# A change to a kernel

A Trainium2 kernel in raw Bass. Each change is traced through the code before it is run; then its result is given, and at the end why.

## The inputs

From the reference program:

~~~python
kernel_name = 'mk_seq_preln_d2_jaxref_r8_2e0dbc'
~~~

The reference program's inputs, by name, type and shape:

~~~text
L0_attn_x: float32 [4, 1024, 128]
L0_attn_Wq: float32 [128, 128]
L0_attn_bq: float32 [128]
L0_attn_Wk: float32 [128, 128]
L0_attn_bk: float32 [128]
L0_attn_Wv: float32 [128, 128]
L0_attn_bv: float32 [128]
L0_attn_Wo: float32 [128, 128]
L0_attn_bo: float32 [128]
L0_ffn_Wr: float32 [128, 8]
L0_ffn_br: float32 [8]
L0_ffn_W1: float32 [8, 128, 128]
L0_ffn_b1: float32 [8, 128]
L0_ffn_W2: float32 [8, 128, 128]
L0_ffn_b2: float32 [8, 128]
L1_attn_Wq: float32 [128, 128]
L1_attn_Wk: float32 [128, 128]
L1_ffn_weight: float32 [128, 128]
L1_ffn_disha: float32 [64, 128]
~~~

## The kernel

This version passes the check below. Parts that the changes do not touch are left out, as marked.

~~~python
from collections import deque
from contextlib import ExitStack
import numpy as np
import concourse.bass as bass
from concourse import mybir
F32 = mybir.dt.float32
BF16 = mybir.dt.bfloat16
U32 = mybir.dt.uint32
ALU = mybir.AluOpType
ACT = mybir.ActivationFunctionType
AX = mybir.AxisListType
P = 128
B, S, D = 4, 1024, 128
H, HD = 16, 8
E, CAP = 8, B * S // 8
TILES = B * S // P
CH = 4
CW = CH * P
CHUNKS = TILES // CH
EPS = 1e-5
GH = 4
NG = B * H // GH
KB = S // P
QC = S // CW
NPROD = 6
Q_PART = (0, 1, 2, 0, 1, 0)
K_PART = (0, 0, 0, 1, 1, 2)
BIASROWS, MAXROWS = 6, 2
AROWS = NPROD * HD + BIASROWS
SROWS = AROWS + MAXROWS
FILL = -3.0e38
NOWHERE = 1 << 20
XG, X1, GATE, ROW = 0, D, 2 * D, 2 * D + 1
# ... lines 34 to 37 left out
def constants():
# ... lines 39 to 53 left out
    after = np.stack([np.where(k > r + 64 * a, FILL, 0.0) for a in range(2)], 1)
    ahead = np.stack([np.where(r + 64 * a > k, FILL, 0.0) for a in range(2)], 1)
    at = np.arange(P) % 32
# ... lines 57 to 76 left out
        last = CH * (c + 1)
# ... lines 78 to 92 left out
UNITS = attention_units()
NU = len(UNITS)
FIRST = [min(u for u in range(NU) if UNITS[u][0] == s) for s in range(QC)]
LAST = [max(u for u in range(NU) if UNITS[u][0] == s) for s in range(QC)]
DIAG = [u for u in range(NU) if UNITS[u][5]]
MAXUNITS = max_units()
NM = len(MAXUNITS)
NM_SLOT = [sum(1 for m in MAXUNITS if m[0] <= slot) for slot in range(QC)]
PAIR, NEAR, FAR, BOTH = ((0, (0,)), (1, (0,))), ((0, (1,)),), ((1, (1,)),), ((0, (0, 1)), (1, (0, 1)))
RING = 3
# ... lines 103 to 113 stand in the diff
              "reciprocals": ("dve", 960), "divide": ("pool", 1250), "bias": ("pool", 1200)}
def exp_items(u):
    return [(u, BOTH)] if 2 * UNITS[u][4] <= CW else [(u, PAIR), (u, NEAR), (u, FAR)]
# ... lines 117 to 123 left out
def plan():
    SEM, DRAIN, COPY, CUT, HOP, MASK = 60, 170, 260, 500, 2600, 660
    s_todo = deque((n, *item) for n in range(NG) for u in range(NU) for item in exp_items(u))
    a_todo = deque((n, k) for n in range(NG) for k in range(NM))
# ... lines 128 to 134 left out
    order, exps_end, turn_use, ring_turn = [], {}, {}, {}
    while s_todo or a_todo or v_todo or t_todo:
# ... lines 137 to 168 left out
        start, _, kind = min((max(pe, w[0]) if max(pe, w[0]) > pe + 300 else pe, w[1], w[2]) for w in ways)
# ... lines 170 to 201 left out
        elif kind == "V":
# ... lines 203 to 214 left out
            b = (n - H // GH - 1) // (H // GH)
            tick = (n - H // GH - 1) % (H // GH) * NU + u
            for name in EARLY_AT.get(tick, []) if 0 <= b < EARLY else []:
                order.append(("E", n, name, b, int(name in EARLY_AT.get(tick - 1, []))))
# ... lines 219 to 224 stand in the diff
                order.append(("E", n, name, 0, c, (head, held[head], turn)))
                pe = max(pe, ring_free[head]) + RING_TIME[name][0] + 2 * DRAIN
                act = max(act, pe + SEM) + RING_TIME[name][1]
# ... lines 228 to 250 left out
def build(nc, x, Wq, bq, Wk, bk, Wv, bv, Wo, bo, Wr, br, W1, b1, W2, b2, W1q, W1k, Wf, disha, consts, out):
    ctx = ExitStack()
    with ctx:
        def sb(name, shape, dt=F32):
            return ctx.enter_context(nc.sbuf_tensor(name, shape, dt))
        def sem(name):
            return ctx.enter_context(nc.semaphore(name))
        bank2 = [ctx.enter_context(nc.psum_tensor(f"bank2_{i}", [P, 2 * CW], F32)) for i in range(2)]
        ring = ctx.enter_context(nc.psum_tensor("ring", [P, RING * CW], F32))
        sums = ctx.enter_context(nc.psum_tensor("sums", [P, CW], F32))
        half = [bank2[0][:, 0:CW], bank2[0][:, CW:2 * CW], bank2[1][:, 0:CW], bank2[1][:, CW:2 * CW]]
        b0, b1_, b2_ = (ring[:, CW * i:CW * i + CW] for i in range(RING))
        b3 = sums[:, :]
        q_dram = nc.dram_tensor("q_rows", (NG, 2, 2, NPROD, HD, S), BF16).ap()
        k_dram = nc.dram_tensor("k_rows", (NG, 2, 2, NPROD, HD, S), BF16).ap()
        o_dram = nc.dram_tensor("weighted_sums", (NG, GH, HD + 1, S), F32).ap()
        slots_dram = nc.dram_tensor("expert_rows", (E * CAP, ROW), F32).ap()
        x1_dram = nc.dram_tensor("x1_rows", (B * S, D), F32).ap()
        y_dram = nc.dram_tensor("expert_out", (E * CAP, D), F32).ap()
        rden_dram = nc.dram_tensor("reciprocals", (EARLY, H, S), F32).ap()
        ident = sb("ident", [P, P])
        identb = sb("identb", [P, P], BF16)
        masks = sb("masks", [P, 3, 2, P], BF16)
        half_pow = sb("half_pow", [P, TILES // 2])
# ... lines 275 to 277 left out
        rows = sb("rows", [P, TILES, ROW])
# ... lines 279 to 288 left out
        r = dict(
            xn2=part([TILES, D]), xt2=part([2, CW]), st=part([2, CW]), rdb=part([S]),
            stats2=part([TILES, 6]), mv2=part([TILES, 2]), ve2=part([TILES]), rs2=part([TILES]), nt2=part([3, TILES]),
            lg=part([TILES, E]), ex=part([TILES, E]), hot=part([TILES, E]), pos=part([TILES, E]), col=part([6, TILES]),
            gate=part([TILES]), slot=part([TILES], U32), hotb=part([TILES, E], BF16),
            seen=part([B, E]), more=part([E]), seenb=part([B, E], BF16))
        w = dict(
            wo=sb("wo", [P, D]), bob=sb("bob", [P, D]), wr=sb("wr", [P, E]), brb=sb("brb", [P, E]), rank=sb("rank", [P, E]),
# ... lines 297 to 299 left out
        centre, wrc, raw, counted = sb("centre", [P, P]), sb("wrc", [P, E]), sb("raw", [P, KB, E]), sb("counted", [P, KB, E])
        centre_ready, row_early = sem("centre_ready"), sem("row_early")
        ot = sb("sums_in", [P, B, S])
        den = sb("denominators", [P, B, P])
        wts_in, xb_ready, bob_in = sem("wts_in"), sem("xb_ready"), sem("bob_in")
        o_in = [sem(f"o_in{b}") for b in range(B)]
        late_in = [sem(f"late_in{c}") for c in range(QC)]
        rden_ready = sem("rden_ready")
        at_ready, x1_ready, x1_out, ve2_ready, pw2_ready, scales_ready = (
# ... lines 309 to 314 stand in the diff
            loads += [(w["wr"][:, :], Wr), (w["brb"][:, :], br.partition_broadcast(P)), (w["rank"][:, :], consts["c_rank"]),
                      (w["sel"][:, :, :].rearrange("p c m -> p (c m)"), consts["c_sel"]),
                      (w["incl"][:, :], consts["c_incl"].bitcast(BF16)), (w["ones"][:, :], consts["c_ones"].bitcast(BF16)),
# ... lines 318 to 323 left out
            for dst, src in loads:
                queue.dma_start(dst, src).then_inc(wts_in, 16)
# ... lines 326 to 341 left out
        xres_in, fill_in, slots_clear = sem("xres_in"), sem("fill_in"), sem("slots_clear")
# ... lines 343 to 357 left out
        def load_operands(sp, n):
# ... lines 359 to 361 left out
            for h in range(2):
                rows = slice(64 * h, 64 * h + HD * NPROD)
# ... lines 364 to 368 left out
        def place_counts(b, cols):
            hotb, seenb = r["hotb"][:, KB * b:KB * b + KB, :], r["seenb"]
            per = cols.rearrange("p (u e) -> p u e", e=E)
            nc.tensor.matmul(cols, w["incl"][:, :], hotb.rearrange("p u e -> p (u e)"), start=True, stop=False, skip_group_check=True)
            if b:
                nc.tensor.matmul(per, w["ones"][:, :], seenb[:, b:b + 1, :].to_broadcast([P, KB, E]), start=False, stop=False,
                                 skip_group_check=True)
            for u in range(KB - 1):
                last = nc.tensor.matmul(per[:, u + 1:KB, :], w["ones"][:, :], hotb[:, u:u + 1, :].to_broadcast([P, KB - 1 - u, E]),
                                        start=False, stop=u == KB - 2, skip_group_check=True)
            return last
        router = Router(nc, r, w, dict(chain=r_chain, ve2_ready=ve2_ready, lg_ready=lg_ready, hot_ready=hot_ready, ex_ready=ex_ready,
                                       slot_ready=slot_ready), rows)
        with att:
# ... lines 383 to 467 left out
                def link(ins):
                    chain[0] += 1
                    ins.then_inc(norm_in, 1)
                    dve.wait_ge(norm_in, chain[0])
                def moments(b):
                    dve.wait_ge(x_in[b], 16)
                    for i in range(KB):
                        last = nc.vector.bn_stats(stats[:, b, i, :], xn[:, KB * b + i, :])
                    link(last)
                    for i in range(KB):
                        last = nc.vector.bn_aggr(mv[:, b, i, :], stats[:, b, i, :])
                    link(last)
                    nc.vector.tensor_scalar_add(ve[:, b, :], mv[:, b, :, 1], EPS).then_inc(var_ready, 1)
                def scales(b):
                    dve.wait_ge(pow_ready, b + 1)
                    v, r = ve[:, b, :], rs[:, b, :]
                    link(nc.vector.scalar_tensor_tensor(nt[:, 0, :], v, -0.5, r, ALU.mult, ALU.mult))
                    link(nc.vector.tensor_tensor(nt[:, 1, :], nt[:, 0, :], r, ALU.mult))
                    link(nc.vector.scalar_tensor_tensor(r, nt[:, 1, :], 1.5, r, ALU.add, ALU.mult))
                    nc.vector.scalar_tensor_tensor(nm[:, b, :], mv[:, b, :, 0], -1.0, r,
                                                   ALU.mult, ALU.mult).then_inc(moments_ready, 1)
# ... lines 489 to 675 left out
            def _(pe):
# ... lines 677 to 680 left out
                def max_scores(n, k):
# ... lines 682 to 697 left out
                    for j, p in enumerate(pairs):
                        for h in range(2):
                            rows = slice(64 * h, 64 * h + AROWS)
# ... lines 701 to 713 left out
                def scores(n, u, heads, use):
# ... lines 715 to 721 left out
                    for bank, (h, pairs) in enumerate(heads, bank0):
                        rows = slice(64 * h, 64 * h + SROWS)
# ... lines 724 to 735 left out
                def weighted_sums(n, u):
# ... lines 737 to 743 left out
                        pe.wait_ge(o_ready, n * QC + slot)
                    for i in range(GH):
                        last = nc.tensor.matmul(psO[32 * i:32 * i + HD + 1, q0:q0 + w], v_all[:, n, kb, i, :],
# ... lines 747 to 755 stand in the diff
                        scores(n, *args)
                    elif kind == "V":
                        weighted_sums(n, *args)
                    elif kind == "E" and args[0] in RING_TIME:
                        name, b, c, (bank, free, _) = args
                        if name == "project" and c == 0:
# ... lines 762 to 764 left out
                        if name == "project":
                            pe.wait_ge(at_ready, QC * b + c + 1)
# ... lines 767 to 779 left out
                                last = nc.tensor.matmul(psS[:, bank, E * i:E * i + E], r["xt2"][:, c, P * i:P * i + P], wrc[:, :],
                                                        start=True, stop=True)
# ... lines 782 to 786 left out
            def _(dve):
                prepare_vector(dve)
                dve.wait_ge(hi_ready, 2 * CHUNKS)
                nc.vector.tensor_scalar_add(centre[:, :], ident[:, :], -1.0 / D).then_inc(centre_ready, 1)
                nc.vector.memset(psO, 0.0).then_inc(o_clear, 1)
                def maxima(n, k):
# ... lines 793 to 795 left out
                    dve.wait_ge(a_fill, n * NM + k + 1)
                    src = psA[(n * NM + k) % 2][:, :, 0:w * len(pairs)].rearrange("p h (j f) -> p h j f", f=w)
                    nc.vector.tensor_reduce(neg_max[:, n % 2, slot, kc, :, pairs[0]:pairs[-1] + 1, t % CH], src,
                                            AX.X, ALU.max, negate=True).then_inc(a_read, 1)
                    if k == NM_SLOT[0]:
                        dve.wait_ge(a_read, n * NM + NM_SLOT[0])
                        both = neg_max[:, n % 2, 0, :, :, :, :].rearrange("p k h j t -> p k h (j t)")
                        nc.vector.tensor_tensor(low_max[:, n % 2, :, :], both[:, 0], both[:, 1], ALU.min).then_inc(low_ready, 1)
# ... lines 804 to 812 stand in the diff
                        dve.wait_ge(x1_ready, args[2] + 1)
                        router.moments(dve, args[2])
                    elif kind == "E" and args[0] == "choose":
                        dve.wait_ge(wts_in, 16 * NLATER)
                        dve.wait_ge(ring_read, RING_TURN["logits", 1])
                        dve.wait_ge(scales_ready, 1)
                        router.scaled(dve, slice(0, KB), raw[:, :, :])
                        router.choose(dve, 0)
                    elif kind == "E" and args[0] == "place":
                        dve.wait_ge(ring_read, RING_TURN["counts", 0])
                        router.place(dve, 0, counted[:, :, :])
            @block.scalar
            def _(act):
                def exps(n, u, heads, use):
# ... lines 827 to 832 left out
                    src = psS[:, bank:bank + len(heads), 0:w * len(pairs)].rearrange("p k (j f) -> p k j f", f=w)
# ... lines 834 to 854 left out
                for kind, n, *args in ORDER:
# ... lines 856 to 859 left out
                    elif kind == "O":
                        sums_out(n, *args)
                    elif kind == "E" and args[0] in RING_TIME:
                        name, b, c, (bank, _, turn) = args
                        act.wait_ge(ring_fill, turn)
                        dst = {"project": r["st"][:, c, :], "centre": wrc[:, :], "turned": r["xt2"][:, c, :],
# ... lines 866 to 871 stand in the diff
            @block.gpsimd
            def _(pool):
                links = [0]
                def mask(n, u):
                    pool.wait_ge(ring_read, EXPS_END[n, u])
                    tri = probs[:, u % NPROBS, :, :, 0:P].rearrange("p h j q -> p (h j) q")
                    nc.gpsimd.affine_select(out=tri, in_=tri, compare_op=ALU.is_ge, fill=0.0, base=0,
                                            pattern=[[0, GH], [1, P]], channel_multiplier=-1).then_inc(masked, 1)
                def cut_maxima(n, slot):
                    if slot == 1:
                        pool.wait_ge(a_read, n * NM + NM_SLOT[slot])
# ... lines 883 to 893 left out
                def add_bias(b, c):
# ... lines 895 to 898 left out
                    x1 = rows[:, CH * k:CH * k + CH, X1:X1 + D]
                    nc.gpsimd.tensor_tensor(x1, x1, w["bob"][:, :].unsqueeze(1).to_broadcast([P, CH, D]),
                                            ALU.add).then_inc(xb_ready, 1)
                def divide(b, c):
# ... lines 903 to 906 left out
                def add_projected(c, turn):
                    pool.wait_ge(ring_read, turn)
                    pool.wait_ge(xb_ready, c + 1)
                    x1 = rows[:, CH * c:CH * c + CH, X1:X1 + D]
# ... lines 911 to 916 left out
                def scales_early():
# ... lines 918 to 924 left out
                    e_link(nc.gpsimd.tensor_tensor(u, r["mv2"][:, c, 0], root, ALU.mult))
                    nc.gpsimd.tensor_scalar(r["nt2"][:, 2, c], u, -1.0, None, ALU.mult).then_inc(scales_ready, 1)
                prepare_gpsimd(pool)
                for kind, n, *args in ORDER:
                    if kind == "M":
                        mask(n, *args)
                    elif kind == "F":
                        cut_maxima(n, *args)
                    elif kind == "E":
                        name, b, c = args[:3]
                        if name == "project":
                            add_projected(c, args[3][2])
# ... lines 937 to 942 stand in the diff
                            pool.wait_ge(slot_ready, 1)
                            nc.gpsimd.tensor_scalar(rows[:, c, XG:XG + D], rows[:, c, X1:X1 + D], r["nt2"][:, 0, c:c + 1],
                                                    r["nt2"][:, 1, c:c + 1], ALU.mult, ALU.add).then_inc(row_early, 1)
                        elif name == "send":
# ... lines 947 to 959 left out
        later_stages(nc, ctx, sb, sem, w, dict(
            rows=rows, ot=ot, den=den, ident=ident, half_pow=half_pow, banks=half + [b0, b1_, b2_, b3],
            wts_in=wts_in, o_in=o_in, late_in=late_in, o_out=o_out, centre=centre, wrc=wrc, load_denominators=load_denominators, load_last_sums=load_last_sums, xb_ready=xb_ready, rden_ready=rden_ready, n_later=NLATER,
            slots_clear=slots_clear, slots_dram=slots_dram, x1_dram=x1_dram, y_dram=y_dram, router=router, place_counts=place_counts,
            at_ready=at_ready, x1_ready=x1_ready, x1_out=x1_out, ve2_ready=ve2_ready, pw2_ready=pw2_ready, scales_ready=scales_ready,
            lg_ready=lg_ready, ex_ready=ex_ready, hot_ready=hot_ready, slot_ready=slot_ready, row_ready=row_ready,
            scattered=scattered), r, out)
def list_schedule(items, hop, soon, trials):
    for i, (_, _, _, after) in items.items():
# ... lines 969 to 971 left out
    for i, (_, _, _, after) in items.items():
# ... lines 973 to 981 left out
    def ordered(key):
# ... lines 983 to 986 left out
        order = []
# ... lines 988 to 1006 left out
    def length(order):
        total = 0.0
        for slower in cases:
            free = dict(dve=0.0, act=0.0, pe=0.0, pool=0.0, lag=0.0)
            done = {}
            for i in order:
                engine, time, at, after = items[i]
# ... lines 1014 to 1022 left out
    for _ in range(trials):
# ... lines 1024 to 1026 left out
        order = ordered(moved)
# ... lines 1028 to 1031 left out
GROUPS = [(QC * b, QC * b + 1) for b in range(EARLY)] + [(k,) for k in range(QC * EARLY, CHUNKS)]
def route_plan():
    DEN_LANDED, SUMS_LANDED = 3500, 5500
    items = {("reciprocal", 0): ("dve", 960, DEN_LANDED, []), ("fold", 0): ("dve", 1000, 2000, []),
             ("fold", 1): ("pe", 1000, 0, [("fold", 0)]), ("fold", 2): ("dve", 500, 0, [("fold", 1)])}
    group = {k: g for g, ks in enumerate(GROUPS) for k in ks}
    K0 = QC * EARLY
    for k in range(CHUNKS):
# ... lines 1040 to 1050 left out
        items["take", k] = ("dve", 450, 0, [("logits", k), ("scales", group[k])])
    for g, ks in enumerate(GROUPS):
        items["power", g] = ("pool", 250 + 780 * len(ks), 0, [("moments", ks[-1])])
        items["scales", g] = ("dve", 800, 0, [("power", g)])
    for r in range(B):
        items["choose", r] = ("dve", 2100, 0, [("take", QC * r + QC - 1)])
# ... lines 1057 to 1071 stand in the diff
        after[:] = [a for a in after if a in items]
    return list_schedule(items, 150, 300, 1500)
ROUTE_ORDER = route_plan()
class Router:
    def __init__(self, nc, r, w, sems, rows):
        self.nc, self.r, self.w, self.sems, self.rows, self.links = nc, r, w, sems, rows, 0
    def link(self, dve, ins):
        self.links += 1
        ins.then_inc(self.sems["chain"], 1)
        dve.wait_ge(self.sems["chain"], self.links)
    def moments(self, dve, k):
        nc, r, rows = self.nc, self.r, self.rows
        for u in range(CH * k, CH * k + CH):
            last = nc.vector.bn_stats(r["stats2"][:, u, :], rows[:, u, X1:X1 + D])
        self.link(dve, last)
        for u in range(CH * k, CH * k + CH):
            last = nc.vector.bn_aggr(r["mv2"][:, u, :], r["stats2"][:, u, :])
# ... lines 1089 to 1094 stand in the diff
        n = c.stop - c.start
        self.link(dve, nc.vector.tensor_tensor(lg, z, r["rs2"][:, c].unsqueeze(2).to_broadcast([P, n, E]), ALU.mult))
        self.link(dve, nc.vector.tensor_tensor(lg, lg, w["brb"][:, :].unsqueeze(1).to_broadcast([P, n, E]), ALU.add))
    def choose(self, dve, b):
        nc, r, w, sems = self.nc, self.r, self.w, self.sems
        c, n = slice(KB * b, KB * b + KB), KB
        lg, hot, col, hotb, seen, seenb, more = (r[k] for k in ("lg", "hot", "col", "hotb", "seen", "seenb", "more"))
        wide = lambda v: v.unsqueeze(2).to_broadcast([P, n, E])
        self.link(dve, nc.vector.tensor_reduce(col[:, 0, c], lg[:, c, :], AX.X, ALU.max))
        nc.vector.tensor_tensor(lg[:, c, :], lg[:, c, :], wide(col[:, 0, c]), ALU.subtract).then_inc(sems["lg_ready"], 1)
        dve.wait_ge(sems["lg_ready"], b + 1)
        self.link(dve, nc.vector.tensor_scalar(hot[:, c, :], lg[:, c, :], 0.0, None, ALU.is_equal))
        self.link(dve, nc.vector.tensor_tensor(hot[:, c, :], hot[:, c, :], w["rank"][:, :].unsqueeze(1).to_broadcast([P, n, E]), ALU.mult))
        self.link(dve, nc.vector.tensor_reduce(col[:, 1, c], hot[:, c, :], AX.X, ALU.max))
        self.link(dve, nc.vector.tensor_tensor(hot[:, c, :], hot[:, c, :], wide(col[:, 1, c]), ALU.is_equal))
        nc.vector.tensor_copy(hotb[:, c, :], hot[:, c, :]).then_inc(sems["hot_ready"], 1)
        if b < EARLY:
            by_expert = hot[:, c, :].rearrange("p u e -> p e u")
            if b == 0:
                self.link(dve, nc.vector.tensor_reduce(seen[:, 1, :], by_expert, AX.X, ALU.add))
            else:
                self.link(dve, nc.vector.tensor_reduce(more, by_expert, AX.X, ALU.add))
                self.link(dve, nc.vector.tensor_tensor(seen[:, b + 1, :], seen[:, b, :], more, ALU.add))
            self.link(dve, nc.vector.tensor_copy(seenb[:, b + 1, :], seen[:, b + 1, :]))
    def place(self, dve, b, counts):
        nc, r, sems = self.nc, self.r, self.sems
        c, n = slice(KB * b, KB * b + KB), KB
        hot, col, pos, gate, ex = (r[k] for k in ("hot", "col", "pos", "gate", "ex"))
        dve.wait_ge(sems["ex_ready"], b + 1)
        nc.vector.tensor_reduce(col[:, 2, c], ex[:, c, :], AX.X, ALU.add)
        self.link(dve, nc.vector.tensor_tensor(pos[:, c, :], counts, hot[:, c, :], ALU.mult))
        nc.vector.reciprocal(col[:, 3, c], col[:, 2, c])
        self.link(dve, nc.vector.tensor_reduce(col[:, 4, c], pos[:, c, :], AX.X, ALU.add))
        self.link(dve, nc.vector.tensor_scalar(col[:, 5, c], col[:, 4, c], float(CAP), None, ALU.is_lt))
        nc.vector.tensor_tensor(gate[:, c], col[:, 5, c], col[:, 3, c], ALU.mult)
        self.link(dve, nc.vector.tensor_scalar(col[:, 1, c], col[:, 1, c], -float(CAP), float(CAP * E + NOWHERE), ALU.mult, ALU.add))
        self.link(dve, nc.vector.tensor_tensor(col[:, 4, c], col[:, 4, c], col[:, 1, c], ALU.add))
        self.link(dve, nc.vector.scalar_tensor_tensor(col[:, 4, c], col[:, 5, c], -float(NOWHERE), col[:, 4, c], ALU.mult, ALU.add))
        nc.vector.tensor_copy(self.rows[:, c, GATE], gate[:, c])
        nc.vector.tensor_tensor(r["nt2"][:, 0, c], r["rs2"][:, c], gate[:, c], ALU.mult)
        nc.vector.tensor_tensor(r["nt2"][:, 1, c], r["nt2"][:, 2, c], gate[:, c], ALU.mult)
        nc.vector.tensor_copy(r["slot"][:, c], col[:, 4, c]).then_inc(sems["slot_ready"], 1)
# ... lines 1137 to 1146 left out
    items = {}
    for j in range(CHUNKS):
        for name, engine, time, after, held in STAGES:
# ... lines 1150 to 1154 left out
def later_stages(nc, ctx, sb, sem, w, shared, r, out):
    rows, ot, den, ident, half_pow, banks, slots_dram, x1_dram, y_dram = (
        shared[k] for k in ("rows", "ot", "den", "ident", "half_pow", "banks", "slots_dram", "x1_dram", "y_dram"))
    wts_in, o_in, xb_ready, rden_ready, n_later, slots_clear = (
        shared[k] for k in ("wts_in", "o_in", "xb_ready", "rden_ready", "n_later", "slots_clear"))
    wo, wr, brb, rank, sel, incl, ones = (w[k] for k in ("wo", "wr", "brb", "rank", "sel", "incl", "ones"))
# ... lines 1161 to 1165 left out
    centre, wrc = shared["centre"], shared["wrc"]
    at = sb("at", [P, 2, CW])
    xn2, xt2, mv2, ve2, rs2, nt2, lg, ex, gate, slot, pos = (
        r[k] for k in ("xn2", "xt2", "mv2", "ve2", "rs2", "nt2", "lg", "ex", "gate", "slot", "pos"))
    router, place_counts = shared["router"], shared["place_counts"]
# ... lines 1171 to 1186 left out
    rb_psum, proj_psum = (sem(n) for n in ("rb_psum", "proj_psum"))
    t2_psum, xt2_ready, base_psum, lg_psum, lg_taken, pos_psum, row_by_dve = (
        sem(n) for n in ("t2_psum", "xt2_ready", "base_psum", "lg_psum", "lg_taken", "pos_psum", "row_by_dve"))
    at_ready, x1_ready, x1_out, ve2_ready, pw2_ready, scales_ready = (
        shared[k] for k in ("at_ready", "x1_ready", "x1_out", "ve2_ready", "pw2_ready", "scales_ready"))
    lg_ready, ex_ready, hot_ready, slot_ready, row_ready, scattered = (
# ... lines 1193 to 1195 left out
        sem(n) for n in ("g_psum", "xgt_ready", "z_psum", "hid_ready", "y_psum", "yb_ready", "ye_ready", "y_out"))
    x2_in, y_in = ([sem(f"{n}{j}") for j in range(CHUNKS)] for n in ("x2_in", "y_in"))
    back_psum, back_ready = sem("back_psum"), sem("back_ready")
    fold_psum, fold_ready = sem("fold_psum"), sem("fold_ready")
# ... lines 1200 to 1204 left out
    res_out = [sem(f"res_out{i}") for i in range(2)]
    psG, psZ, psY = banks[0:2], banks[2:4], banks[4:6]
    psT3, psU, psS, psMix, psT4, psOut = banks[0], banks[1], banks[2], banks[3:5], banks[5], banks[6]
# ... lines 1208 to 1214 stand in the diff
        for slot in range(QC):
            sp.wait_ge(shared["o_out"][slot], 16 * GH * NG)
        shared["load_denominators"](sp, B - 1)
        shared["load_last_sums"](sp, 0)
        for k in range(CHUNKS):
            sp.wait_ge(x1_ready, k + 1)
            sp.dma_start(x1_dram[CW * k:CW * k + CW, :].rearrange("(u p) d -> p u d", p=P),
                         rows[:, CH * k:CH * k + CH, X1:X1 + D]).then_inc(x1_out, 16)
        sp.wait_ge(x1_out, 16 * CHUNKS)
        for j in range(CHUNKS):
            for q in range(B):
                src = x1_dram[S * q:S * q + S, :].rearrange("(u t) d -> t u d", t=32)
                sp.dma_start(x2[32 * q:32 * q + 32, CH * j:CH * j + CH, :], src[:, CH * j:CH * j + CH, :]).then_inc(x2_in[j], 16)
        sp.wait_ge(scattered, 16 * TILES)
# ... lines 1229 to 1242 left out
    def _(pool):
        def power(g):
# ... lines 1245 to 1283 left out
    def _(dve):
        chain = [0]
        def link(ins):
            chain[0] += 1
            ins.then_inc(v_chain, 1)
            dve.wait_ge(v_chain, chain[0])
        def divide(k):
            c = k - K0
            dve.wait_ge(rb_psum, c + 1)
# ... lines 1293 to 1300 stand in the diff
                dve.wait_ge(t2_psum, k - K1 + 1)
            nc.vector.tensor_tensor(x1, x1, psProj[k % 4].rearrange("p (i d) -> p i d", i=CH), ALU.add).then_inc(x1_ready, 1)
# ... lines 1303 to 1313 stand in the diff
            c = slice(CH * k, CH * k + CH)
            link(nc.vector.tensor_tensor(lg[:, c, :], psT2[k % 2][:, 0:CH * E].rearrange("p (u e) -> p u e", e=E),
                                         rs2[:, c].unsqueeze(2).to_broadcast([P, CH, E]), ALU.mult))
            nc.vector.tensor_tensor(lg[:, c, :], lg[:, c, :], brb[:, :].unsqueeze(1).to_broadcast([P, CH, E]), ALU.add).then_inc(lg_taken, 1)
        dve.wait_ge(wts_in, 16 * n_later)
        for name, i in ROUTE_ORDER:
            if name == "reciprocal":
                dve.wait_ge(o_in[EARLY], 16)
                nc.vector.reciprocal(den[:, EARLY, :], den[:, EARLY, :]).then_inc(rden_ready, 1)
# ... lines 1323 to 1326 left out
            elif name == "moments":
                dve.wait_ge(x1_ready, i + 1)
                router.moments(dve, i)
            elif name == "scales":
                scales(i)
            elif name == "take":
                take_logits(i)
            elif name == "choose":
# ... lines 1335 to 1341 stand in the diff
                nc.vector.tensor_copy(aqk[:, :], psFold[:, 0:P])
                nc.vector.tensor_copy(wot[:, :], psFold[:, 2 * P:3 * P])
                nc.vector.tensor_tensor(wft[:, :], psFold[:, P:2 * P], dis[:, :], ALU.add).then_inc(fold_ready, 1)
            elif name == "fold" and i == 2:
                dve.wait_ge(fold_psum, 2)
                nc.vector.tensor_copy(wfc[:, :], psFold[:, 0:P])
                nc.vector.tensor_copy(wow[:, :], psFold[:, P:P + E]).then_inc(fold_ready, 1)
            elif name == "gated_last":
                dve.wait_ge(slot_ready, B)
                for u in range(TILES - CH, TILES):
                    nc.vector.tensor_scalar(rows[:, u, XG:XG + D], rows[:, u, X1:X1 + D], nt2[:, 0, u:u + 1], nt2[:, 1, u:u + 1],
                                            ALU.mult, ALU.add).then_inc(row_by_dve, 1)
        dve.wait_ge(back_psum, 1)
        nc.vector.tensor_copy(back[:, :], psBack[:, 0:TILES]).then_inc(back_ready, 1)
# ... lines 1356 to 1365 left out
        def moments(z, j):
            c = range(CH * j, CH * j + CH)
            for u in c:
                last = nc.vector.bn_stats(stats[:, z, u, :], x2[:, u, :])
            link(last)
            for u in c:
                last = nc.vector.bn_aggr(mv[:, z, u, :], stats[:, z, u, :])
            link(last)
            t = slice(CH * j, CH * j + CH)
            nc.vector.tensor_scalar_add(ve[:, z, t], mv[:, z, t, 1], EPS).then_inc(ve_ready[z], 1)
# ... lines 1376 to 1388 left out
        def mix(j):
# ... lines 1390 to 1394 left out
            for i in range(CH):
                u = CH * j + i
                c0 = (i % 2) * (CW // 2)
# ... lines 1398 to 1427 left out
    def _(pe):
        pe.wait_ge(wts_in, 16 * n_later)
        def reciprocals(k):
# ... lines 1431 to 1433 left out
            else:
                pe.wait_ge(at_ready, k)
            for i in range(CH):
                last = nc.tensor.matmul(psRb[:, P * i:P * i + P], sel[:, CH * c + i, :], den[:, EARLY, :], start=True, stop=True)
            last.then_inc(rb_psum, 1)
# ... lines 1439 to 1447 stand in the diff
        def turned(k):
            if k < K0:
                pe.wait_ge(x1_ready, k + 1)
            else:
                pe.wait_ge(xb_ready, CHUNKS)
            if k - 2 >= K1:
                pe.wait_ge(lg_taken, k - 1 - K1)
# ... lines 1455 to 1457 left out
        def by_columns(k, stop):
            pe.wait_ge(xt2_ready, k - K1 + 1)
# ... lines 1460 to 1472 left out
        nc.tensor.transpose(psFold[:, 2 * P:3 * P], wo[:, :], ident[:, :]).then_inc(fold_psum, 1)
        for name, i in ROUTE_ORDER:
# ... lines 1475 to 1482 left out
            elif name == "logits":
                (by_columns(i, True) if i < K0 else by_sums(i)).then_inc(lg_psum, 1)
            elif name == "fold" and i == 1:
                pe.wait_ge(fold_ready, 1)
                nc.tensor.matmul(psFold[:, 0:P], centre[:, :], wft[:, :], start=True, stop=True)
# ... lines 1488 to 1495 stand in the diff
        for b in range(B):
            for q in range(B):
                last = nc.tensor.matmul(psBack[32 * b:32 * b + 32, 0:TILES].rearrange("p (w q) -> p w q", q=B)[:, :, q],
                                        ident[:, 32 * q:32 * q + 32], r["col"][:, 4, KB * b:KB * b + KB], start=True, stop=True,
# ... lines 1500 to 1504 left out
        pe.wait_ge(scattered, 16 * TILES)
        pe.wait_ge(lg_taken, CHUNKS - K1)
# ... lines 1507 to 1558 left out
        def mixed(j):
# ... lines 1560 to 1562 left out
            for i in range(CH):
                c0 = (i % 2) * (CW // 2)
# ... lines 1565 to 1597 left out
    def _(act):
        def columns(k):
            act.wait_ge(t2_psum, k - K1 + 1)
            if k - 2 >= K1:
# ... lines 1602 to 1609 stand in the diff
            if name == "columns":
                columns(i)
            elif name == "exps":
                act.wait_ge(lg_ready, i + 1)
                nc.scalar.activation(ex[:, KB * i:KB * i + KB, :], lg[:, KB * i:KB * i + KB, :], ACT.Exp).then_inc(ex_ready, 1)
# ... lines 1615 to 1672 left out
def kernel(**inputs):
# ... lines 1674 to 1676 left out
    arrays, args, consts = {}, [], {}
# ... lines 1678 to 1681 left out
    for name, a in constants().items():
        arrays[name] = a
        consts[name] = nc.dram_tensor(name, a.shape, mybir.dt.from_np(a.dtype), kind="ExternalInput").ap()
# ... lines 1685 to 1687 left out
~~~

## The check

Each version is built for the chip and then run in the instruction-level simulator with its race detector on. The run must end, and the outputs must be finite and agree with the reference within bounds. A version can fail by a data race, a semaphore race, a deadlock, NaN or inf, wrong values, a read of memory that it has not written, or a refusal by the build. The simulator fills memory that was never written with NaN and refuses most reads of bytes that still belong to an earlier tile.

## Change 1, to the kernel above

~~~diff
--- before.py
+++ after.py
@@ -103,11 +103,18 @@
 NPROBS = 4
 VGROUP = 1
 EARLY = B - 1
-EARLY_AT = {6: ["reciprocals"], 7: ["store_reciprocals"], 9: ["load_reciprocals"], 20: ["divide"], 21: ["divide"],
-            23: ["bias"], 24: ["bias"]}
+EARLY_AT = {6: ["reciprocals"], 7: ["store_reciprocals"], 9: ["load_reciprocals"], 11: ["bias"], 14: ["bias"], 20: ["divide"], 21: ["divide"]}
+TAIL_AT = {116: [("project", 2)], 117: [("project", 3), ("add", 2), ("add", 3), ("moments", 2)],
+           119: [("turned", 2), ("columns", 2), ("moments", 3), ("power", 1)], 120: [("turned", 3), ("columns", 3), ("scales", 1)],
+           121: [("logits", 2)], 122: [("project", 4)], 123: [("logits", 3), ("choose", 1), ("add", 4), ("moments", 4)],
+           124: [("project", 5)], 125: [("counts", 1), ("exps", 1), ("add", 5), ("moments", 5), ("power", 2)],
+           126: [("turned", 4), ("columns", 4), ("place", 1)], 127: [("turned", 5), ("columns", 5), ("scales", 2)],
+           128: [("logits", 4)], 129: [("logits", 5), ("choose", 2)], 131: [("counts", 2), ("exps", 2), ("place", 2)]}
+TAIL_PE = {"project": 900, "turned": 700, "logits": 500, "counts": 500}
 FIRST_AT = {28: ("project", 0), 34: ("project", 1), 40: ("moments", 0), 44: ("moments", 1), 50: ("power", 0), 56: ("scales", 0),
             57: ("centre", 0), 62: ("turned", 0), 64: ("logits", 0), 66: ("turned", 1), 68: ("logits", 1), 72: ("choose", 0), 73: ("exps", 0),
             75: ("counts", 0), 79: ("place", 0), **{84 + 2 * i: ("gated", i) for i in range(KB)}, **{87 + 2 * i: ("send", i) for i in range(KB)}}
+LATE_PROJ, LATE_TURN, LATE_LG = {2: 0, 3: 1, 4: 1, 5: 3}, {2: 2, 3: 3, 4: 0, 5: 1}, {1: 0, 2: 3}
 RING_TIME = {"project": (1000, 600), "centre": (250, 200), "turned": (500, 600), "logits": (500, 200), "counts": (350, 230)}
 EARLY_TIME = {"moments": ("dve", 1500), "power": ("pool", 1750), "scales": ("pool", 1200), "choose": ("dve", 2600), "exps": ("act", 300), "place": ("dve", 2500),
               "gated": ("pool", 800), "send": ("pool", 1300),
@@ -219,6 +226,10 @@
                 engine, time = EARLY_TIME.get(name, (None, 0))
                 dve += time * (engine == "dve")
                 pool += time * (engine == "pool")
+            for name, c in TAIL_AT.get((n - H // GH - 1) * NU + u, []):
+                assert not a_todo
+                order.append(("E", n, "late_" + name, c // QC, c))
+                pe += TAIL_PE[name] + 2 * DRAIN if name in TAIL_PE else 0
             name, c = FIRST_AT.get((n - H // GH - 1) * NU + u, (None, 0))
             if name in RING_TIME:
                 turn += 1
@@ -309,6 +320,7 @@
             sem(n) for n in ("at_ready", "x1_ready", "x1_out", "ve2_ready", "pw2_ready", "scales_ready"))
         lg_ready, ex_ready, hot_ready, slot_ready, row_ready, scattered = (
             sem(n) for n in ("lg_ready", "ex_ready", "hot_ready", "slot_ready", "row_ready", "scattered"))
+        late_proj, late_turn, late_xt, late_lg, late_pos = (sem(n) for n in ("late_proj", "late_turn", "late_xt", "late_lg", "late_pos"))
         rden_out, rdb_in, e_chain, r_chain = sem("rden_out"), sem("rdb_in"), sem("e_chain"), sem("r_chain")
         def load_later_weights(queue):
             loads = [(w["wo"][H * d:H * d + H, :], Wo.rearrange("(h d) n -> d h n", d=HD)[d]) for d in range(HD)]
@@ -747,9 +759,51 @@
                                                 probs[:, u % NPROBS, i // 2, i % 2, 0:w], start=u in FIRST, stop=u in LAST,
                                                 tile_position=(0, 32 * i))
                     last.then_inc(pv_done, 1)
+                def late_project(k):
+                    if k == QC:
+                        pe.wait_ge(a_read, NG * NM)
+                    elif k == QC + 2:
+                        pe.wait_ge(x1_ready, QC + 2)
+                    elif k == QC + 3:
+                        pe.wait_ge(late_xt, 2)
+                    pe.wait_ge(at_ready, k + 1)
+                    for i in range(CH):
+                        last = nc.tensor.matmul(half[LATE_PROJ[k]][:, P * i:P * i + P],
+                                                ot[:, k // QC, CW * (k % QC) + P * i:CW * (k % QC) + P * i + P], w["wo"][:, :],
+                                                start=True, stop=True)
+                    last.then_inc(late_proj, 1)
+                def late_turned(k):
+                    pe.wait_ge(x1_ready, k + 1)
+                    if k == QC + 2:
+                        pe.wait_ge(lg_ready, 2)
+                    for i in range(CH):
+                        last = nc.tensor.transpose(half[LATE_TURN[k]][:, P * i:P * i + P], rows[:, CH * k + i, X1:X1 + D], ident[:, :])
+                    last.then_inc(late_turn, 1)
+                def late_logits(k):
+                    pe.wait_ge(late_xt, k - QC + 1)
+                    if k == 2 * QC:
+                        pe.wait_ge(x1_ready, 3 * QC)
+                    for i in range(CH):
+                        c0 = E * (CH * (k % QC) + i)
+                        last = nc.tensor.matmul(half[LATE_LG[k // QC]][:, c0:c0 + E], r["xt2"][:, k % 2, P * i:P * i + P], wrc[:, :],
+                                                start=True, stop=True)
+                    last.then_inc(late_lg, 1)
+                def late_counts(b):
+                    pe.wait_ge(hot_ready, b + 1)
+                    pe.wait_ge(late_xt, 1)
+                    pe.wait_ge(slot_ready, b)
+                    place_counts(b, half[2][:, 0:KB * E]).then_inc(late_pos, 1)
                 for kind, n, *args in ORDER:
                     if kind == "A":
                         max_scores(n, *args)
+                    elif kind == "E" and args[0] == "late_project":
+                        late_project(args[2])
+                    elif kind == "E" and args[0] == "late_turned":
+                        late_turned(args[2])
+                    elif kind == "E" and args[0] == "late_logits":
+                        late_logits(args[2])
+                    elif kind == "E" and args[0] == "late_counts":
+                        late_counts(args[2])
                     elif kind == "T":
                         turn_maxima(n, *args)
                     elif kind == "S":
@@ -804,9 +858,39 @@
                 def reciprocals(b):
                     dve.wait_ge(o_in[b], 32)
                     nc.vector.reciprocal(den[:, b, :], den[:, b, :]).then_inc(rden_ready, 1)
+                def late_add(k):
+                    dve.wait_ge(late_proj, k - QC + 1)
+                    dve.wait_ge(xb_ready, k + 1)
+                    x1 = rows[:, CH * k:CH * k + CH, X1:X1 + D]
+                    nc.vector.tensor_tensor(x1, x1, half[LATE_PROJ[k]].rearrange("p (i d) -> p i d", i=CH), ALU.add).then_inc(x1_ready, 1)
+                def late_columns(k):
+                    dve.wait_ge(late_turn, k - QC + 1)
+                    if k >= 2 * QC:
+                        dve.wait_ge(late_lg, k - 2 * QC + 1)
+                    nc.vector.tensor_copy(r["xt2"][:, k % 2, :], half[LATE_TURN[k]]).then_inc(late_xt, 1)
+                def late_choose(b):
+                    dve.wait_ge(late_lg, QC * b)
+                    dve.wait_ge(scales_ready, b + 1)
+                    router.scaled(dve, slice(KB * b, KB * b + KB), half[LATE_LG[b]][:, 0:KB * E].rearrange("p (u e) -> p u e", e=E))
+                    router.choose(dve, b)
                 for kind, n, *args in ORDER:
                     if kind == "A":
                         maxima(n, *args)
+                    elif kind == "E" and args[0] == "late_add":
+                        late_add(args[2])
+                    elif kind == "E" and args[0] == "late_moments":
+                        dve.wait_ge(x1_ready, args[2] + 1)
+                        router.moments(dve, args[2])
+                    elif kind == "E" and args[0] == "late_columns":
+                        late_columns(args[2])
+                    elif kind == "E" and args[0] == "late_scales":
+                        dve.wait_ge(pw2_ready, args[2] + 1)
+                        router.scales(dve, slice(KB * args[2], KB * args[2] + KB)).then_inc(scales_ready, 1)
+                    elif kind == "E" and args[0] == "late_choose":
+                        late_choose(args[2])
+                    elif kind == "E" and args[0] == "late_place":
+                        dve.wait_ge(late_pos, args[2])
+                        router.place(dve, args[2], half[2][:, 0:KB * E].rearrange("p (u e) -> p u e", e=E))
                     elif kind == "E" and args[0] == "reciprocals":
                         reciprocals(args[1])
                     elif kind == "E" and args[0] == "moments":
@@ -866,6 +950,10 @@
                                "logits": raw[:, CH * c:CH * c + CH, :].rearrange("p u e -> p (u e)"),
                                "counts": counted[:, :, :].rearrange("p u e -> p (u e)")}[name]
                         nc.scalar.copy(dst, psS[:, bank, 0:dst.shape[-1]]).then_inc(ring_read, 1)
+                    elif kind == "E" and args[0] == "late_exps":
+                        act.wait_ge(lg_ready, args[2] + 1)
+                        c = slice(KB * args[2], KB * args[2] + KB)
+                        nc.scalar.activation(r["ex"][:, c, :], r["lg"][:, c, :], ACT.Exp).then_inc(ex_ready, 1)
                     elif kind == "E" and args[0] == "exps":
                         act.wait_ge(lg_ready, 1)
                         nc.scalar.activation(r["ex"][:, 0:KB, :], r["lg"][:, 0:KB, :], ACT.Exp).then_inc(ex_ready, 1)
@@ -937,6 +1025,10 @@
                         elif name == "power":
                             pool.wait_ge(ve2_ready, QC)
                             nc.gpsimd.tensor_tensor(r["rs2"][:, 0:KB], r["ve2"][:, 0:KB], half_pow[:, 0:KB], ALU.pow).then_inc(pw2_ready, 1)
+                        elif name == "late_power":
+                            pool.wait_ge(ve2_ready, QC * (c + 1))
+                            t = slice(KB * c, KB * c + KB)
+                            nc.gpsimd.tensor_tensor(r["rs2"][:, t], r["ve2"][:, t], half_pow[:, 0:KB], ALU.pow).then_inc(pw2_ready, 1)
                         elif name == "scales":
                             scales_early()
                         elif name == "gated":
@@ -1057,15 +1149,16 @@
         items["exps", r] = ("act", 280, 0, [("choose", r)])
         items["counts", r] = ("pe", 1200, 0, [("choose", r), ("fold", 2)] + [("place", r - 1)] * (r > 0))
         items["place", r] = ("dve", 2400, 0, [("counts", r), ("exps", r)])
-        items["gated", r] = ("act", 3800 if r < EARLY else 1900, 0, [("place", r)])
+        for i in range(QC if r < EARLY else 1):
+            items["gated", QC * r + i] = ("act", 1900, 0, [("place", r)])
         if r == EARLY:
             items["gated_last", 0] = ("dve", 1300, 0, [("place", r)])
         for u in range(KB * r, KB * r + KB):
-            items["send", u] = ("pool", 1280, 0, [("gated", r)] if u < TILES - CH else [("gated_last", 0)])
-    for i in [(name, k) for name in ("project", "add", "moments", "turned", "columns", "logits", "take") for k in GROUPS[0]]:
+            items["send", u] = ("pool", 1280, 0, [("gated", u // CH)] if u < TILES - CH else [("gated_last", 0)])
+    for i in [(name, k) for name in ("project", "add", "moments", "turned", "columns", "logits", "take") for k in range(K0)]:
         del items[i]
-    for name in ("power", "scales", "choose", "exps", "counts", "place", "gated"):
-        del items[name, 0]
+    for i in [(name, b) for name in ("power", "scales", "choose", "exps", "counts", "place") for b in range(EARLY)] + [("gated", c) for c in range(QC)]:
+        del items[i]
     for u in range(KB):
         del items["send", u]
     for _, _, _, after in items.values():
@@ -1089,6 +1182,13 @@
         self.link(dve, last)
         c = slice(CH * k, CH * k + CH)
         nc.vector.tensor_scalar_add(r["ve2"][:, c], r["mv2"][:, c, 1], EPS).then_inc(self.sems["ve2_ready"], 1)
+    def scales(self, dve, c):
+        nc, r = self.nc, self.r
+        rs2, ve2, nt2 = r["rs2"], r["ve2"], r["nt2"]
+        self.link(dve, nc.vector.scalar_tensor_tensor(nt2[:, 0, c], ve2[:, c], -0.5, rs2[:, c], ALU.mult, ALU.mult))
+        self.link(dve, nc.vector.tensor_tensor(nt2[:, 1, c], nt2[:, 0, c], rs2[:, c], ALU.mult))
+        self.link(dve, nc.vector.scalar_tensor_tensor(rs2[:, c], nt2[:, 1, c], 1.5, rs2[:, c], ALU.add, ALU.mult))
+        return nc.vector.scalar_tensor_tensor(nt2[:, 2, c], r["mv2"][:, c, 0], -1.0, rs2[:, c], ALU.mult, ALU.mult)
     def scaled(self, dve, c, z):
         nc, r, w = self.nc, self.r, self.w
         lg = r["lg"][:, c, :]
@@ -1208,7 +1308,7 @@
     psProj, psRb, psT2 = banks[0:4], banks[6], banks[4:6]
     psFold = psPos = banks[7]
     psBack = banks[6]
-    K0, K1 = QC * EARLY, QC
+    K0 = K1 = QC * EARLY
     block = ctx.enter_context(nc.Block())
     @block.sync
     def _(sp):
@@ -1293,8 +1393,8 @@
             dve.wait_ge(shared["late_in"][c], 16)
             nc.vector.tensor_tensor(at[:, c, :], ot[:, EARLY, CW * c:CW * c + CW], psRb, ALU.mult).then_inc(at_ready, 1)
         def add(k):
-            dve.wait_ge(proj_psum, k - QC + 1)
-            if k == QC:
+            dve.wait_ge(proj_psum, k - K1 + 1)
+            if k == K0:
                 dve.wait_ge(xb_ready, CHUNKS)
             x1 = rows[:, CH * k:CH * k + CH, X1:X1 + D]
             if k >= K0:
@@ -1303,11 +1403,7 @@
         def scales(g):
             c = slice(CH * GROUPS[g][0], CH * GROUPS[g][-1] + CH)
             dve.wait_ge(pw2_ready, g + 1)
-            link(nc.vector.scalar_tensor_tensor(nt2[:, 0, c], ve2[:, c], -0.5, rs2[:, c], ALU.mult, ALU.mult))
-            link(nc.vector.tensor_tensor(nt2[:, 1, c], nt2[:, 0, c], rs2[:, c], ALU.mult))
-            link(nc.vector.scalar_tensor_tensor(rs2[:, c], nt2[:, 1, c], 1.5, rs2[:, c], ALU.add, ALU.mult))
-            nc.vector.scalar_tensor_tensor(nt2[:, 2, c], mv2[:, c, 0], -1.0, rs2[:, c],
-                                           ALU.mult, ALU.mult).then_inc(scales_ready, 1)
+            router.scales(dve, c).then_inc(scales_ready, 1)
         def take_logits(k):
             dve.wait_ge(lg_psum, k - K1 + 1)
             dve.wait_ge(scales_ready, 1 + [k in g for g in GROUPS].index(True))
@@ -1335,7 +1431,7 @@
                 dve.wait_ge(lg_taken, QC * (i + 1) - K1)
                 router.choose(dve, i)
             elif name == "place":
-                dve.wait_ge(pos_psum, i)
+                dve.wait_ge(pos_psum, i - EARLY + 1)
                 router.place(dve, i, psPos[:, KB * E * i:KB * E * i + KB * E].rearrange("p (u e) -> p u e", e=E))
             elif name == "fold" and i == 0:
                 dve.wait_ge(fold_psum, 1)
@@ -1439,9 +1535,7 @@
         def project(k):
             if k >= K0:
                 pe.wait_ge(at_ready, k + 1)
-            if k >= QC + 4:
-                pe.wait_ge(x1_ready, k - 3)
-            src = ot[:, k // QC, CW * (k % QC):CW * (k % QC) + CW] if k < K0 else at[:, k - K0, :]
+            src = at[:, k - K0, :]
             for i in range(CH):
                 last = nc.tensor.matmul(psProj[k % 4][:, P * i:P * i + P], src[:, P * i:P * i + P], wo[:, :], start=True, stop=True)
             last.then_inc(proj_psum, 1)
@@ -1488,8 +1582,7 @@
                 nc.tensor.matmul(psFold[:, P:P + E], wot[:, :], wrc[:, :], start=True, stop=True).then_inc(fold_psum, 1)
             elif name == "counts":
                 pe.wait_ge(hot_ready, i + 1)
-                if i == 1:
-                    pe.wait_ge(fold_ready, 2)
+                pe.wait_ge(fold_ready, 2)
                 pe.wait_ge(slot_ready, i)
                 place_counts(i, psPos[:, KB * E * i:KB * E * i + KB * E]).then_inc(pos_psum, 1)
         pe.wait_ge(slot_ready, B)
@@ -1602,8 +1695,8 @@
                 act.wait_ge(lg_psum, k - 1 - K1)
             nc.scalar.copy(xt2[:, k % 2, :], psT2[k % 2]).then_inc(xt2_ready, 1)
         def gated(i):
-            act.wait_ge(slot_ready, i + 1)
-            for u in range(KB * i, min(KB * i + KB, TILES - CH)):
+            act.wait_ge(slot_ready, i // QC + 1)
+            for u in range(CH * i, CH * i + CH):
                 nc.scalar.activation(rows[:, u, XG:XG + D], rows[:, u, X1:X1 + D], ACT.Identity, bias=nt2[:, 1, u:u + 1],
                                      scale=nt2[:, 0, u:u + 1]).then_inc(row_ready, 1)
         for name, i in ROUTE_ORDER:
~~~

### Trace

1. The diff, hunk by hunk.
 - Constants: `EARLY_AT` moves "bias" from ticks 23, 24 to 11, 14. `TAIL_AT`, `TAIL_PE` and the bank maps `LATE_PROJ`, `LATE_TURN`, `LATE_LG` are new.
 - `plan()`: appends "late_" entries and asserts `not a_todo`.
 - Five semaphores: late_proj, late_turn, late_xt, late_lg, late_pos.
 - PE: late project, turned, logits and counts on half[0..3].
 - DVE: late add, moments, columns, scales, choose and place.
 - ACT: late exps into ex. Pool: late power into rs2.
 - `route_plan`: stages for b < 3 removed, except gated and send of batches 1 and 2; gated is per chunk.
 - `Router.scales` is factored out. `K0 = K1 = 6`; add, project, counts, place and gated are re-indexed.

2. Constants: QC = 2, CHUNKS = 8, KB = 8, EARLY = 3, NG = 16, H // GH = 4. The last tail tick is 131 = (15-5)*12+11, which fits NU = 12. Batch b then covers n-5 = 4b upward, with local ticks 0 to 47.

3. Banks of the late stages, in issue order.
 - project 2 writes half[0] after `a_read >= NG * NM`, so every maximum has been taken. project 3 writes half[1] behind the same wait.
 - add 2 and add 3 raise x1_ready to 3 and 4; the Pool gave 1 and 2.
 - turned 2 (half[2]) waits x1_ready 3, and turned 3 (half[3]) waits 4.
 - logits 2 and 3 write half[0], columns 0 to 63, after add 2 has read it; turned 2's wait covers that.
 - project 4 waits x1_ready 4 before reusing half[1].
 - project 5 waits late_xt 2 before reusing half[3].
 - counts 1 in half[2] waits late_xt 1.
 Each reuse has its reader counted.

4. Second half of the tail.
 - turned 4 reuses half[0] behind lg_ready 2. `scaled` links its read of half[0] before that increment.
 - turned 5 reuses half[1] behind x1_ready 6, past add 4 (value 5).
 - logits 4 reuses half[3] behind `x1_ready >= 6`, which is add 5.
 - counts 2 waits slot_ready 2, so place 1 has read half[2].
 - xt2 slot 0 is rewritten by columns 4 after late_lg 1, and slot 1 by columns 5 after late_lg 2.
 These all hold.

5. Could a wait never be met?
 - power 1 needs ve2_ready 4, given by moments 3 at tick 119; power 2 needs 6, given by moments 5 at 125, both earlier or in the same tick on DVE.
 - scales 1 needs pw2_ready 2 and scales 2 needs 3.
 - choose 1 needs late_lg 2, from logits 3, listed first at tick 123. choose 2 needs 4, from logits 5 at 129.
 - counts 2 needs hot_ready 3, from choose 2.
 No cycle appears.

6. Handover to the later block.
 - project(6) writes psProj[2] = half[2], last read by place 2. It waits at_ready 7, which DVE raises in divide(6), after place 2 in its strict FIFO.
 - add(6) waits proj_psum 1 = k-K1+1.
 - place(3) waits pos_psum 1 = 3-3+1.
 - gated(6) waits slot_ready 4. gated(2..5) wait 2, 2, 3, 3.
 - sends read chunk u // 4. The counts agree.

7. `Router.scales` keeps the three links and returns the last instruction for the scales_ready increment. late_power uses r["rs2"] columns 8 to 15 and 16 to 23 with half_pow 0:8, so the shapes match. All Pool operands are in SBUF. Late entries carry (name, b, c), which the Pool's `args[:3]` accepts, and the "late_" prefix keeps them out of `RING_TIME`.

8. Now the moved "bias". The unchanged context line is `order.append(("E", n, name, b, int(name in EARLY_AT.get(tick - 1, []))))`. The chunk index is therefore 1 only if the same name stands at the preceding tick.
 - Before, tick 23: `EARLY_AT.get(22)` is empty, giving c = 0; tick 24 finds "bias" at 23, giving c = 1.
 - "divide" at 20 and 21 still gives 0 and 1.
 - After, tick 11: `EARLY_AT.get(10)` is empty, giving c = 0. Tick 14: `EARLY_AT.get(13)` is empty, giving c = 0 again.
 So each early batch issues the bias entry with c = 0 twice and never with c = 1.

9. What this does in `add_bias(b, c)`. The line computing k is left out; with those two arguments it selects chunk k, and the body is `nc.gpsimd.tensor_tensor(x1, x1, w["bob"]..., ALU.add).then_inc(xb_ready, 1)` on rows CH*k to CH*k+3. For b = 0 the entries select chunk 0 twice; for b = 1 chunk 2 twice; for b = 2 chunk 4 twice. Of chunks 0 to 5, chunks 1, 3 and 5 get no bias. xb_ready still reaches 2, 4 and 6, so `late_add`'s `xb_ready >= k + 1` and `add_projected` pass. If bo is non-zero, the values in `rows` are wrong.

10. Is the second add ordered behind the first? It reads and rewrites the bytes that the first one wrote, on the Pool. The only Pool wait on xb_ready printed is in `add_projected`, first reached at tick 28 for b = 0. Between ticks 11 and 14 the printed Pool work is `mask`, whose `ring_read` wait is on ACT increments, and ACT observes no xb_ready. This kernel guards dependent accesses on one engine with its own semaphores: `link`, `e_link`, and the Pool waiting for its own xb_ready. The Trainium skill, on the GPSIMD engine, says completion gates only what waits on the instruction's semaphore and does not hold back the next Pool instruction. Previously the two adds touched different chunks and needed no wait. A linked operation inside `cut_maxima` could fall in this gap, but those lines and their positions are left out.

11. Forecast. The tail banks close, the tightest being half[3] under logits 4, closed by `pe.wait_ge(x1_ready, 3 * QC)`. The fault is the doubled bias chunk. It gives an unordered read-modify-write of the same rows on the Pool, which the race detector should meet first. If a hidden link orders the pair, the misplaced bias remains.

Verdict before the run: it fails with a data race (chance of passing: 8 in 100).

### Result

The version failed with a data race.

~~~text
RaceCondition: Single-core race (core 0)
READ(rows) without proper synchronization with prior op WRITE(rows) which is Pool instruction #105, but this READ is only synchronized with Pool instructions through #103.
Prior Instruction I-8743 :  PL TensorTensor wait:S[xres_in]>=16 out=[dt.float32@rows_set+128:[[8224, 128], [257, 4], [1, 128]]] in=[dt.float32@rows_set+128:[[8224, 128], [257, 4], [1, 128]], dt.float32@bob_set:[[128, 128], [0, 4], [1, 128]]] op=AluOpType.add  update:S[xb_ready]++1
Current Instruction I-8748 :  PL TensorTensor wait:S[xres_in]>=16 out=[dt.float32@rows_set+128:[[8224, 128], [257, 4], [1, 128]]] in=[dt.float32@rows_set+128:[[8224, 128], [257, 4], [1, 128]], dt.float32@bob_set:[[128, 128], [0, 4], [1, 128]]] op=AluOpType.add  update:S[xb_ready]++1
~~~

## Trying a fix

Steps 8 to 10 found it: Pool instructions #105 and the reader I-8748 are the bias adds of ticks 11 and 14, both on chunk 0 of `rows`, with synchronization only through #103. The repair must give the second entry c = 1 without moving it from tick 14.

~~~diff
--- before.py
+++ after.py
@@ -223,5 +223,5 @@
             tick = (n - H // GH - 1) % (H // GH) * NU + u
             for name in EARLY_AT.get(tick, []) if 0 <= b < EARLY else []:
-                order.append(("E", n, name, b, int(name in EARLY_AT.get(tick - 1, []))))
+                order.append(("E", n, name, b, int(any(name in EARLY_AT.get(t, []) for t in range(tick)))))
                 engine, time = EARLY_TIME.get(name, (None, 0))
                 dve += time * (engine == "dve")
~~~

Any earlier tick now counts, so bias gets c = 0 at 11 and c = 1 at 14, divide keeps 0 and 1, and single entries keep 0. The adds touch separate chunks. The remaining risk is a fault hidden behind this early race, in the late banks, the left-out readers of half, or the order of the per-chunk gated items against the sends. The printed waits for the banks hold. Chance of passing: 77 in 100.

The patched version passed the check.

The run bears out the cause and shows no second fault behind it; the patched version was not run on a chip. The patch cures the fault: the two adds work on different rows, with no wait added and both ticks kept, so it gives up nothing of the change. By the printed index line, moving one tick of the table so that the two entries are adjacent would also give c = 0 and c = 1. The pass covers the late stages only together with the rest.

## Why change 1 failed

The chunk number was a test on the preceding tick, so it told the two bias entries apart only while they stood on adjacent ticks. Before the change 23 and 24 did, and the adds needed no order between them. The rule that a Pool access must be synchronized with the earlier Pool write of the same bytes comes from the message.

On a chip (not run) chunk 1 gets no bias, whatever the timing, and chunk 0 gets it twice if the second add sees the first one's result. The ordering hazard is less clear: both adds start at partition 0, so each Q7 core meets its own partitions, and the Trainium skill's stale-read case, on the GPSIMD engine, is about different cores.

The trace in hindsight. Steps 8 to 10 decided it. The result settles step 10's doubt about a linked operation in the left-out part of `cut_maxima`: nothing there covered the first add. It also bears out step 9's chunk 0, which rested on a left-out line computing k. The wrong values named there were not reached in the run; the patched version does not have them. Step 2's NU = 12 also rests on left-out lines. Its local ticks 0 to 47 do not hold for batch 2: NG = 16 ends n - 5 at 10, so with NU = 12 that batch has local ticks 0 to 35 only. Every tick in `EARLY_AT` is below that, so nothing that step 9 counts is lost. The bank and semaphore counts in steps 3 to 6 agree with the printed code, and the patched version keeps those lines.

To carry over. When a schedule table's ticks are moved, check every line that derives an index from neighbouring ticks: here the chunk number depended on two entries of the same name being adjacent.
